# A change to a kernel

A Trainium2 kernel in raw Bass. Each change is traced through the code before it is run; then its result is given, and at the end why.

## The inputs

The reference program's inputs, by name, type and shape:

~~~text
x: float32 [2, 128, 256]
ctx_2048: float32 [2, 2048, 256]
mask_BxS2_bk0: bool [2, 2048]
L0_attn_in_proj_w: float32 [256, 1024]
L0_attn_conv_w: float32 [512, 1, 4]
L0_attn_conv_b: float32 [512]
L0_attn_x_proj_w: float32 [512, 160]
L0_attn_dt_proj_w: float32 [128, 512]
L0_attn_dt_proj_b: float32 [512]
L0_attn_out_proj_w: float32 [512, 256]
L0_attn_A_log: float32 [512, 16]
L0_attn_D_param: float32 [512]
L0_ffn_gate_w: float32 [16, 256]
L0_ffn_w13: float32 [16, 352, 256]
L0_ffn_w2: float32 [16, 256, 176]
L0_ffn_sw13: float32 [704, 256]
L0_ffn_sw2: float32 [256, 352]
~~~

## The kernel

This version passes the check below. Parts that the changes do not touch are left out, as marked.

~~~python
from contextlib import ExitStack
import concourse.bass as bass
from concourse import mybir
F32 = mybir.dt.float32
BF16 = mybir.dt.bfloat16
U8 = mybir.dt.uint8
ALU = mybir.AluOpType
ACT = mybir.ActivationFunctionType
AX = mybir.AxisListType
def build(nc, x, ctx_t, ctx_n, mask, in_w, chan, x_w, dt_w, out_w, gate_w, w13, w2, out):
    P = 128
    B, T, D = x.shape
    KEYS = ctx_n.shape[1]
    KD = D // P
    KB = KEYS // 512
    C = out_w.shape[0]
    CT = C // P
    R = dt_w.shape[0]
    N = (x_w.shape[1] - R) // 2
    TAPS = 4
    E = gate_w.shape[1]
    PAIRS = w13.shape[0]
    I = w13.shape[3] // 2
    TOPK = 6
    HC = [(0, P), (P, P), (2 * P, 2 * I - 2 * P)]
    SCALE = float(D) ** -0.5
    LN_EPS, RMS_EPS = 1e-5, 1e-6
    MASKED = -1e30
    NBC = 2 * N * T // 512
    with ExitStack() as ctx:
# ... lines 31 to 34 left out
        def sem(name):
            return ctx.enter_context(nc.semaphore(name))
        work = psum("work", [P, 4, 512])
        tr_ps = psum("tr_ps", [P, 512])
        xt_ps = psum("xt_ps", [P, 512])
        tok_ps = psum("tok_ps", [P, 512])
        acc_ps = psum("acc_ps", [P, 512])
# ... lines 42 to 47 stand in the diff
        ctx_len = KD * KEYS
        def ctxT_sb(b):
            return big[:, 2 * b * ctx_len:(2 * b + 1) * ctx_len].rearrange("p (c k) -> p c k", c=KD)
        def ctxN_sb(b):
            return big[:, (2 * b + 1) * ctx_len:(2 * b + 2) * ctx_len].rearrange("p (c d) -> p c d", d=D)
        def w13_sb(p):
            n = KD * 4 * I
            return big[:, p * n:(p + 1) * n].rearrange("p (c e i) -> p c e i", c=KD, e=2)
        def w2_off(p):
            return w13_len + (PAIRS - 1 - p) * 3 * D
        def w2_sb(p):
            return big[:, w2_off(p):w2_off(p) + 3 * D].rearrange("p (c d) -> p c d", c=3)
        inw_sb = sb("inw_sb", [P, KD, 2 * C])
        xw_sb = sb("xw_sb", [P, CT, R + 2 * N])
        dtw_sb = sb("dtw_sb", [P, C])
# ... lines 63 to 66 left out
        half_sb = sb("half_sb", [P, CT, TAPS + 1])
        negA_sb = sb("negA_sb", [P, CT, N])
        ones_bf = sb("ones_bf", [1, P], BF16)
        ident = sb("ident", [P, P])
        ident_bf = sb("ident_bf", [P, P], BF16)
        pick = sb("pick", [3 * 2 * N, 2 * N], BF16)
# ... lines 73 to 83 left out
        xT_sb = sb("xT_sb", [P, B, KD, T])
        probs = sb("probs", [P, 2, KEYS])
        p_sb = probs[:, 0, :]
        pT_sb = probs[:, 1, :].rearrange("p (c t) -> p c t", t=T)
        bc0 = sb("bc0", [P, 2 * N * T])
        bc_sb = [bc0[:, :], probs[:, :, :].rearrange("p a k -> p (a k)")]
        mx4 = sb("mx4", [P, B, KB])
# ... lines 91 to 97 left out
        hpad = sb("hpad", [P, CT, T + TAPS - 1])
        cg = sb("cg", [P, CT, T])
        th = sb("th", [P, CT, T])
        thg = sb("thg", [P, CT, T])
        z_sb = sb("z_sb", [P, CT, T])
        u_sb = sb("u_sb", [P, B, CT, T])
# ... lines 104 to 108 left out
        rr = sb("rr", [P, B, 3])
        dtn = sb("dtn", [P, R])
        dtT = sb("dtT", [P, T])
        bcn = sb("bcn", [P, 2, N])
        bcr = sb("bcr", [P, 2, N])
        parts = sb("parts", [P, 3, 2, N], BF16)
        partsT = sb("partsT", [3 * 2 * N, T], BF16)
        dA = sb("dA", [P, 2, N, T])
        st = sb("st", [P, 2, N, T])
        mask_u8 = st[0:1, 0].rearrange("p n t -> p (n t)")[:, 0:B * KEYS // 4].bitcast(U8)
        y_sb = sb("y_sb", [P, T])
# ... lines 120 to 124 left out
        mask_sb = ffn_buf[0:1, 0:B * KEYS // 2].bitcast(BF16)
# ... lines 126 to 136 left out
        cw = sb("cw", [P, B, E + 2])
        ld_x, ld_mask, ld_inw, ld_chan = sem("ld_x"), sem("ld_mask"), sem("ld_inw"), sem("ld_chan")
# ... lines 139 to 156 stand in the diff
                tke_ready tkr_ready cw_ready cw_const sentinel
                gu_ready tg_ready t1_ready hf_ready tr_ready hT_ready w2_done fin_ready""".split():
            s[name] = sem(name)
        bn_done = [sem(f"bn_done{l}") for l in range(3)]
        var_ready = [sem(f"var_ready{l}") for l in range(3)]
        ve_ready = [sem(f"ve_ready{l}") for l in range(3)]
        rstd_ready = [sem(f"rstd_ready{l}") for l in range(3)]
# ... lines 164 to 169 stand in the diff
            def load_ctx(b):
                src = ctx_t[b].rearrange("(c p) k -> p c k", p=P)
                for j in range(KB):
                    sp.dma_start(ctxT_sb(b)[:, :, j * 512:(j + 1) * 512],
                                 src[:, :, j * 512:(j + 1) * 512]).then_inc(ld_ctxT[b][j], 16)
                nat = ctx_n[b].rearrange("(c p) d -> p c d", p=P)
                half = KEYS // P // 2
                for j in range(2):
                    sp.dma_start(ctxN_sb(b)[:, j * half:(j + 1) * half, :],
                                 nat[:, j * half:(j + 1) * half, :]).then_inc(ld_ctxN[b][j], 16)
            sp.dma_start(x_sb[:, :, :], x.rearrange("b t d -> t b d")).then_inc(ld_x, 16)
            sp.dma_start(mask_u8[:, :], mask).then_inc(ld_mask, 16)
            load_ctx(0)
            sp.dma_start(inw_sb[:, :, :], in_w.rearrange("(c p) n -> p c n", p=P)).then_inc(ld_inw, 16)
            sp.dma_start(chan_sb[:, :, :], chan).then_inc(ld_chan, 16)
            sp.dma_start(xw_sb[:, :, :], x_w.rearrange("(c p) n -> p c n", p=P)).then_inc(ld_xw, 16)
            sp.dma_start(dtw_sb[:, :], dt_w).then_inc(ld_dtw, 16)
            load_ctx(1)
# ... lines 188 to 199 stand in the diff
            early2 = [p for p in range(PAIRS) if w2_off(p) >= 4 * ctx_len]
            for p in early:
# ... lines 202 to 204 left out
            sp.wait_ge(s["readout_ready"], 2)
            for p in range(PAIRS):
# ... lines 207 to 215 left out
        def _(pool):
# ... lines 217 to 223 left out
            def rsqrt_var(l, b):
                pool.wait_ge(var_ready[l], b + 1)
                g.tensor_scalar(ve[:, b, l:l + 1], mv[:, b, l, 1:2], LN_EPS, None, ALU.add).then_inc(ve_ready[l], 1)
                pool.wait_ge(ve_ready[l], b + 1)
                g.tensor_tensor(rstd[:, b, l:l + 1], ve[:, b, l:l + 1], neghalf[:, 0:1],
                                ALU.pow).then_inc(rstd_ready[l], 1)
            def rsqrt_rms(b):
                pool.wait_ge(s["ss_ready"], 3 * (b + 1))
                g.tensor_scalar(sse[:, b, :], ss[:, b, :], RMS_EPS, None, ALU.add).then_inc(s["sse_ready"], 1)
                pool.wait_ge(s["sse_ready"], b + 1)
                g.tensor_tensor(rr[:, b, :], sse[:, b, :], neghalf[:, :], ALU.pow).then_inc(s["rr_ready"], 1)
# ... lines 235 to 244 stand in the diff
            rsqrt_var(0, 0)
# ... lines 246 to 260 stand in the diff
            a = nc.scalar
            def xT_copy(l, b):
                act.wait_ge(xT_psum[l], b + 1)
                a.copy(xT_sb[:, b].rearrange("p c t -> p (c t)"), xt_ps[:, 0:D]).then_inc(xT_ready[l], 1)
            def softmax_exp(b):
                act.wait_ge(s["nm_ready"], b + 1)
                for j in range(KB):
                    a.activation(p_sb[:, j * 512:(j + 1) * 512], work[:, j, :], ACT.Exp, bias=nm[:, b:b + 1],
                                 scale=SCALE, accum_out=sum4[:, b, j:j + 1]).then_inc(s["probs_ready"], 1)
# ... lines 270 to 307 stand in the diff
                    act.wait_ge(s["dt_ready"], b + 1)
                if k >= 2:
                    act.wait_ge(s["scan_done"], k - 1)
                for n in range(N):
                    last = a.activation(dA[:, k % 2, n, 1:T], dt_sb[:, b, i, 1:T], ACT.Exp,
                                        scale=negA_sb[:, i, n:n + 1])
                last.then_inc(s["dA_ready"], 1)
            def gate_exp(b):
                act.wait_ge(s["nlg_ready"], b + 1)
                a.activation(ex[:, :], lg_ps, ACT.Exp, bias=nlg[:, b:b + 1],
                             accum_out=exs[:, :]).then_inc(s["ex_ready"], 1)
            def ffn_tanh(b, p):
                for e in range(2):
                    k = 2 * (PAIRS * b + p) + e
# ... lines 322 to 324 left out
                    a.activation(tg[:, k % 4, :], work[:, k % 4, 0:I], ACT.Tanh, scale=0.5).then_inc(s["tg_ready"], 1)
            def hT_copy(b, p):
                k = PAIRS * b + p
                act.wait_ge(s["tr_ready"], k + 1)
                if k >= 2:
                    act.wait_ge(s["w2_done"], k - 1)
                a.copy(hT[:, k % 2, 0:2 * P], tr_ps[:, 0:2 * P]).then_inc(s["hT_ready"], 1)
# ... lines 332 to 366 stand in the diff
            decays(1, 1)
            ffn_tanh(0, 0)
            for p in range(1, PAIRS):
# ... lines 370 to 373 left out
            hT_copy(0, PAIRS - 1)
            xT_copy(2, 1)
# ... lines 376 to 380 left out
            hT_copy(1, PAIRS - 1)
        @block.vector
        def _(dve):
# ... lines 384 to 388 left out
            def ln_apply(l, b, src):
                if l:
                    dve.wait_ge(xT_psum[l - 1], b + 1)
# ... lines 392 to 401 stand in the diff
                v.tensor_scalar(nm[:, b:b + 1], mx[:, b:b + 1], -SCALE, None, ALU.mult).then_inc(s["nm_ready"], 1)
                v.tensor_scalar(valid[:, b:b + 1], mx[:, b:b + 1], 0.1 * MASKED, None,
                                ALU.is_gt).then_inc(s["valid_ready"], 1)
            def pT_copy(b, j):
                dve.wait_ge(s["pT_psum"], KB * b + j + 1)
                v.tensor_copy(probs[:, 1, j * 512:(j + 1) * 512], work[:, j, :]).then_inc(s["pT_dve"], 1)
            def attn_sums(b):
                dve.wait_ge(s["probs_ready"], KB * (b + 1))
                v.reduce_sum(rsum[:, b:b + 1], sum4[:, b, :], AX.X).then_inc(s["sum_done"], 1)
# ... lines 411 to 414 left out
                v.tensor_tensor(rvalid[:, b:b + 1], rinv[:, b:b + 1], valid[:, b:b + 1],
                                ALU.mult).then_inc(s["rvalid_ready"], 1)
            def residual1(b):
                dve.wait_ge(s["readout_ready"], b + 1)
                dve.wait_ge(s["rvalid_ready"], b + 1)
                v.scalar_tensor_tensor(out=x1_sb[:, b, :], in0=ro_ps, scalar=rvalid[:, b:b + 1],
                                       in1=x_sb[:, b, :], op0=ALU.mult, op1=ALU.add).then_inc(s["x1_ready"], 1)
                dve.wait_ge(s["x1_ready"], b + 1)
                ln_stats(1, b, x1_sb[:, b, :])
# ... lines 424 to 452 stand in the diff
                v.tensor_copy(parts[:, 0], bcn[:, :, :]).then_inc(s["part0"], 1)
                dve.wait_ge(s["part0"], b + 1)
                v.tensor_tensor(bcr[:, :, :], bcn[:, :, :], parts[:, 0], ALU.subtract).then_inc(s["rest1"], 1)
                dve.wait_ge(s["rest1"], b + 1)
                v.tensor_copy(parts[:, 1], bcr[:, :, :]).then_inc(s["part1"], 1)
                dve.wait_ge(s["part1"], b + 1)
# ... lines 459 to 479 stand in the diff
                dve.wait_ge(s["q_ready"], b + 1)
                dve.wait_ge(s["ln_ready"], b + 1)
                v.tensor_tensor(dt_sb[:, b], z_sb[:, :, :], th[:, :, :], ALU.add).then_inc(s["dt_ready"], 1)
                dve.wait_ge(s["dt_ready"], b + 1)
                v.tensor_tensor(dtu_sb[:, b], dt_sb[:, b], u_sb[:, b], ALU.mult).then_inc(s["dtu_ready"], 1)
            def scan(b, i):
                k = CT * b + i
                cm = bc_sb[b][:, N * T:2 * N * T]
                flat = st[:, k % 2].rearrange("p n t -> p (n t)")
                dve.wait_ge(s["dA_ready"], k + 1)
                dve.wait_ge(s["dBu_ready"], k + 1)
                v.tensor_tensor_scan(flat, dA[:, k % 2].rearrange("p n t -> p (n t)"), flat, 0.0,
# ... lines 492 to 508 stand in the diff
            def residual2(b):
                dve.wait_ge(s["op_ready"], b + 1)
                v.tensor_tensor(x2_sb[:, b, :], op_ps, x1_sb[:, b, :], ALU.add).then_inc(s["x2_ready"], 1)
# ... lines 512 to 514 left out
            def route(b):
                dve.wait_ge(s["lg_ready"], b + 1)
                v.tensor_reduce(nlg[:, b:b + 1], lg_ps, AX.X, ALU.max, negate=True).then_inc(s["nlg_ready"], 1)
# ... lines 518 to 539 left out
            def ffn_h(b, p):
                if p == 0:
                    dve.wait_ge(s["cw_ready"], b + 1)
                k0 = 2 * (PAIRS * b + p)
                for k in (k0, k0 + 1):
                    dve.wait_ge(s["tg_ready"], k + 1)
                    v.scalar_tensor_tensor(out=tg[:, k % 4, :], in0=tg[:, k % 4, :], scalar=1.0,
                                           in1=work[:, k % 4, 0:I], op0=ALU.add, op1=ALU.mult)\
                        .then_inc(s["t1_ready"], 1)
                if k0 >= 4:
                    dve.wait_ge(s["tr_ready"], k0 // 2 - 1)
                for k in (k0, k0 + 1):
                    e = k - k0
                    dve.wait_ge(s["t1_ready"], k + 1)
                    v.scalar_tensor_tensor(out=h_sb[:, (k0 // 2) % 2, e * I:(e + 1) * I], in0=tg[:, k % 4, :],
                                           scalar=cw[:, b, 2 * p + e:2 * p + e + 1],
                                           in1=work[:, k % 4, I:2 * I], op0=ALU.mult, op1=ALU.mult)\
                        .then_inc(s["hf_ready"], 1)
            def finish(b):
                dve.wait_ge(s["w2_done"], PAIRS * (b + 1))
                v.tensor_tensor(fin_sb[:, b, :], acc_ps[:, b * D:(b + 1) * D], x2_sb[:, b, :],
                                ALU.add).then_inc(s["fin_ready"], 1)
            v.memset(ones_bf[:, :], 1.0).then_inc(s["ones_ready"], 1)
            v.memset(hpad[:, :, 0:TAPS - 1], 0.0).then_inc(s["pads_ready"], 1)
# ... lines 564 to 570 left out
            ln_stats(0, 1, x_sb[:, 1, :])
# ... lines 572 to 579 stand in the diff
            v.tensor_tensor(tmp_pick[:, :], ident[0:3 * Q, 0:Q], ident[0:3 * Q, Q:2 * Q],
                            ALU.add).then_inc(s["pick_half"], 1)
# ... lines 582 to 588 stand in the diff
            dve.wait_ge(ld_chan, 16)
            v.tensor_scalar(half_sb[:, :, :], chan_sb[:, :, 0:TAPS + 1], 0.5, None, ALU.mult)\
                .then_inc(s["half_ready"], 1)
# ... lines 592 to 629 stand in the diff
            residual2(1)
            finish(0)
            route(1)
            for p in range(PAIRS):
                ffn_h(1, p)
            finish(1)
        @block.tensor
        def _(pe):
            t_ = nc.tensor
            def xT(l, b):
                pe.wait_ge(xn_ready[l], b + 1)
                if l == 0 and b == 0:
                    pe.wait_ge(s["ident_ready"], 1)
# ... lines 643 to 720 stand in the diff
                pe.wait_ge(ld_outw, 16)
                for i in range(CT):
                    last = t_.matmul(op_ps, sg_sb[:, b, i, :], outw_sb[:, i, :], start=(i == 0), stop=(i == CT - 1))
                last.then_inc(s["op_ready"], 1)
            def router(b):
                xT(2, b)
                pe.wait_ge(xT_ready[2], b + 1)
                pe.wait_ge(ld_gw, 16)
# ... lines 729 to 747 stand in the diff
                    pe.wait_ge(s["hT_ready"], 2 * k)
# ... lines 749 to 756 stand in the diff
                    last = t_.matmul(acc_ps[:, b * D:(b + 1) * D], hT[0:m, k % 2, c * P:(c + 1) * P],
# ... lines 758 to 780 stand in the diff
    import concourse.bacc as bacc
    from concourse.bass_utils import run_bass_kernel_spmd as run
    a = {k: np.asarray(v) for k, v in inputs.items()}
    C = a["L0_attn_out_proj_w"].shape[0]
# ... lines 785 to 788 left out
    E, I2, D = a["L0_ffn_w13"].shape
    I = I2 // 2
    sw13 = a["L0_ffn_sw13"].reshape(2, 2, I, D).transpose(1, 0, 2, 3).reshape(2, I2, D)
    w13 = np.concatenate([a["L0_ffn_w13"], sw13], axis=0).reshape(-1, 2, I2, D).transpose(0, 3, 1, 2)
# ... lines 793 to 807 left out
~~~

## The check

Each version is built for the chip and then run in the instruction-level simulator with its race detector on. The run must end, and the outputs must be finite and agree with the reference within bounds. A version can fail by a data race, a semaphore race, a deadlock, NaN or inf, wrong values, a read of memory that it has not written, or a refusal by the build. The simulator fills memory that was never written with NaN and refuses most reads of bytes that still belong to an earlier tile.

## Change 1, to the kernel above

~~~diff
--- before.py
+++ after.py
@@ -42,6 +42,13 @@
         ro_ps = tok_ps[:, 0:D]
         op_ps = tok_ps[:, D:2 * D]
         lg_ps = xt_ps[:, 256:256 + E]
+        xp_ps = xt_ps[:, D:D + R + 2 * N]
+        h_ps = acc_ps
+        z_ps = acc_ps
+        gate_ps = tr_ps
+        dtT_ps = tr_ps[:, 0:T]
+        partsT_ps = tr_ps[0:6 * N, T:T + T // 2].bitcast(BF16)
+        bc_ps = [tr_ps, acc_ps]
         w13_len = PAIRS * KD * 4 * I
         w2_len = PAIRS * 3 * D
         big = sb("big", [P, w13_len + w2_len])
@@ -139,18 +146,17 @@
         ld_xw, ld_dtw, ld_outw, ld_gw = sem("ld_xw"), sem("ld_dtw"), sem("ld_outw"), sem("ld_gw")
         ld_ctxT = [[sem(f"ld_ctxT{b}{j}") for j in range(KB)] for b in range(B)]
         ld_ctxN = [[sem(f"ld_ctxN{b}{j}") for j in range(2)] for b in range(B)]
-        ld_w13 = [sem(f"ld_w13_{p}") for p in range(PAIRS)]
-        ld_w2 = [sem(f"ld_w2_{p}") for p in range(PAIRS)]
+        ld_ffn = [sem(f"ld_ffn{p}") for p in range(PAIRS)]
         stored = sem("stored")
         s = {}
         for name in """zeroed ident_ready ident_bf_ready pick_half pick_ready mask_ready ones_ready consts_ready
                 half_ready A_exp A_ready pads_ready dA0_ready
                 scores_ready max4_done max_done nm_ready valid_ready probs_ready pT_psum pT_act pT_dve
                 readout_ready sum_done rinv_done rvalid_ready x1_ready
-                h_ready gate_ready hpad_ready tap_act tap_done tanh_h u_ready tanh_g sg_ready
+                h_ready gate_ready hpad_ready tap0_done tap_done tanh_h u_ready tanh_g sg_ready
                 xp_ready ss_ready sse_ready rr_ready dtn_ready bcn_ready part0 rest1 part1 part2
                 dtT_psum dtT_ready partsT_psum partsT_ready z_psum z_ready abs_ready e_ready w_ready nc_ready
-                ln_ready q_ready dt_ready dtu_ready bc_psum bcB_ready bcC_ready
+                ln_ready q_ready dt_ready dtu_ready bc_psum bc_even bc_odd y_psum
                 dA_ready dBu_ready scan_done mulC_done y_ready y2_ready yg_ready
                 op_ready x2_ready
                 lg_ready nlg_ready ex_ready exr_ready sc_ready v8_ready v8s_ready tks_ready rep_ready chosen_ready
@@ -164,6 +170,16 @@
         xn_ready = [sem(f"xn_ready{l}") for l in range(3)]
         xT_psum = [sem(f"xT_psum{l}") for l in range(3)]
         xT_ready = [sem(f"xT_ready{l}") for l in range(3)]
+        on_pe = [True] * CT + [False] * CT
+        def state_used(eng, k):
+            if on_pe[k]:
+                eng.wait_ge(s["y_psum"], sum(on_pe[:k + 1]))
+            else:
+                eng.wait_ge(s["y_ready"], k + 1 - sum(on_pe[:k + 1]))
+        def bc_copied(eng, b, n):
+            eng.wait_ge(s["bc_even"], NBC // 2 * b + (n + 1) // 2)
+            if n > 1:
+                eng.wait_ge(s["bc_odd"], NBC // 2 * b + n // 2)
         block = ctx.enter_context(nc.Block())
         @block.sync
         def _(sp):
@@ -188,12 +204,12 @@
             sp.dma_start(outw_sb[:, :, :], out_w.rearrange("(c p) n -> p c n", p=P)).then_inc(ld_outw, 16)
             sp.dma_start(gw_sb[:, :, :], gate_w.rearrange("(c p) n -> p c n", p=P)).then_inc(ld_gw, 16)
             def load_w13(p):
-                sp.dma_start(w13_sb(p), w13[p].rearrange("(c k) e i -> k c e i", k=P)).then_inc(ld_w13[p], 16)
+                sp.dma_start(w13_sb(p), w13[p].rearrange("(c k) e i -> k c e i", k=P)).then_inc(ld_ffn[p], 16)
             def load_w2(p):
                 rows = w2[p * 2 * I:(p + 1) * 2 * I, :]
                 sp.dma_start(w2_sb(p)[:, 0:2, :],
-                             rows[0:2 * P, :].rearrange("(c k) d -> k c d", k=P)).then_inc(ld_w2[p], 16)
-                sp.dma_start(w2_sb(p)[0:HC[2][1], 2, :], rows[2 * P:2 * I, :]).then_inc(ld_w2[p], 16)
+                             rows[0:2 * P, :].rearrange("(c k) d -> k c d", k=P)).then_inc(ld_ffn[p], 16)
+                sp.dma_start(w2_sb(p)[0:HC[2][1], 2, :], rows[2 * P:2 * I, :]).then_inc(ld_ffn[p], 16)
             sp.wait_ge(s["readout_ready"], 1)
             n13 = KD * 4 * I
             early = [p for p in range(PAIRS) if (p + 1) * n13 <= 2 * ctx_len]
@@ -235,10 +251,10 @@
             def inputs(b, i):
                 if i == 0:
                     pool.wait_ge(s["dtu_ready"], b + 1)
-                    pool.wait_ge(s["bcB_ready"], NBC // 2 * (b + 1))
+                    bc_copied(pool, b, NBC // 2)
                 k = CT * b + i
                 if k >= 2:
-                    pool.wait_ge(s["y_ready"], k - 1)
+                    state_used(pool, k - 2)
                 bm = bc_sb[b][:, 0:N * T].rearrange("p (n t) -> p n t", n=N)
                 g.tensor_tensor(st[:, k % 2], bm, dtu_sb[:, b, i:i + 1, :].to_broadcast([P, N, T]),
                                 ALU.mult).then_inc(s["dBu_ready"], 1)
@@ -246,15 +262,17 @@
             rsqrt_var(0, 1)
             rsqrt_var(1, 0)
             rsqrt_rms(0)
+            rsqrt_var(1, 1)
             inputs(0, 0)
             inputs(0, 1)
+            rsqrt_rms(1)
             inputs(0, 2)
-            rsqrt_var(1, 1)
             inputs(0, 3)
-            rsqrt_rms(1)
+            inputs(1, 0)
+            inputs(1, 1)
             rsqrt_var(2, 0)
-            for i in range(CT):
-                inputs(1, i)
+            inputs(1, 2)
+            inputs(1, 3)
             rsqrt_var(2, 1)
         @block.scalar
         def _(act):
@@ -270,38 +288,35 @@
             def pT_copy(b, j):
                 act.wait_ge(s["pT_psum"], KB * b + j + 1)
                 a.copy(probs[:, 1, j * 512:(j + 1) * 512], work[:, j, :]).then_inc(s["pT_act"], 1)
-            def front(b):
-                act.wait_ge(s["hpad_ready"], b + 1)
-                act.wait_ge(s["half_ready"], 1)
-                for i in range(CT):
-                    a.activation(cg[:, i, :], hpad[:, i, TAPS - 1:], ACT.Identity,
-                                 scale=half_sb[:, i, TAPS - 1:TAPS],
-                                 bias=half_sb[:, i, TAPS:TAPS + 1]).then_inc(s["tap_act"], 1)
+            def gate_tanh(b):
+                if b:
+                    act.wait_ge(s["dt_ready"], b)
                 act.wait_ge(s["gate_ready"], b + 1)
-                a.activation(thg[:, :, :].rearrange("p c t -> p (c t)"), work[:, 1, :], ACT.Tanh,
+                a.activation(thg[:, :, :].rearrange("p c t -> p (c t)"), gate_ps[:, :], ACT.Tanh,
                              scale=0.5).then_inc(s["tanh_g"], 1)
+            def conv_tanh(b):
                 act.wait_ge(s["tap_done"], (TAPS - 1) * CT * (b + 1))
                 a.activation(th[:, :, :], cg[:, :, :], ACT.Tanh).then_inc(s["tanh_h"], 1)
             def squares(b):
                 act.wait_ge(s["xp_ready"], b + 1)
                 for k, (lo, n) in enumerate([(0, R), (R, N), (R + N, N)]):
-                    a.activation(z_sb[:, 0, 0:n], work[:, 2, lo:lo + n], ACT.Square, scale=float(n) ** -0.5,
+                    a.activation(z_sb[:, k, 0:n], xp_ps[:, lo:lo + n], ACT.Square, scale=float(n) ** -0.5,
                                  accum_out=ss[:, b, k:k + 1]).then_inc(s["ss_ready"], 1)
-                    act.wait_ge(s["ss_ready"], 3 * b + k + 1)
             def dt_side(b):
                 act.wait_ge(s["dtT_psum"], b + 1)
-                a.copy(dtT[:, :], work[:, 2, 256:256 + T]).then_inc(s["dtT_ready"], 1)
-            def softplus(b):
+                a.copy(dtT[:, :], dtT_ps).then_inc(s["dtT_ready"], 1)
+            def softplus_exp(b):
                 act.wait_ge(s["z_ready"], b + 1)
                 a.activation(th[:, :, :], z_sb[:, :, :], ACT.Abs).then_inc(s["abs_ready"], 1)
                 act.wait_ge(s["abs_ready"], b + 1)
                 a.activation(thg[:, :, :], th[:, :, :], ACT.Exp, scale=-1.0).then_inc(s["e_ready"], 1)
+            def softplus_ln(b):
                 act.wait_ge(s["w_ready"], b + 1)
                 a.activation(th[:, :, :], cg[:, :, :], ACT.Ln).then_inc(s["ln_ready"], 1)
-            def c_copy(b, j):
-                act.wait_ge(s["bc_psum"], NBC * b + NBC // 2 + j + 1)
-                lo = (NBC // 2 + j) * 512
-                a.copy(bc_sb[b][:, lo:lo + 512], work[:, j, :]).then_inc(s["bcC_ready"], 1)
+            def bc_copy(b, j):
+                act.wait_ge(s["bc_psum"], NBC * b + j + 1)
+                a.copy(bc_sb[b][:, j * 512:(j + 1) * 512], bc_ps[j % 2][:, :])\
+                    .then_inc(s["bc_odd" if j % 2 else "bc_even"], 1)
             def decays(b, i):
                 k = CT * b + i
                 if i == 0:
@@ -332,35 +347,40 @@
                 m = HC[2][1]
                 a.copy(hT[0:m, k % 2, 2 * P:3 * P], tr_ps[0:m, 2 * P:3 * P]).then_inc(s["hT_ready"], 1)
             xT_copy(0, 0)
+            xT_copy(0, 1)
             softmax_exp(0)
             pT_copy(0, 0)
             pT_copy(0, 2)
             act.wait_ge(ld_chan, 16)
             a.activation(negA_sb[:, :, :], chan_sb[:, :, TAPS + 3:NCH], ACT.Exp).then_inc(s["A_exp"], 1)
             xT_copy(1, 0)
-            front(0)
+            gate_tanh(0)
+            conv_tanh(0)
+            softmax_exp(1)
             squares(0)
             dt_side(0)
-            softplus(0)
+            softplus_exp(0)
+            pT_copy(1, 0)
+            for j in (1, 3, 5):
+                bc_copy(0, j)
+            softplus_ln(0)
+            bc_copy(0, 7)
+            pT_copy(1, 2)
             act.wait_ge(s["A_ready"], 1)
             act.wait_ge(s["dA0_ready"], 2)
             decays(0, 0)
-            for j in range(4):
-                c_copy(0, j)
-            xT_copy(0, 1)
+            xT_copy(1, 1)
+            gate_tanh(1)
             decays(0, 1)
-            softmax_exp(1)
-            pT_copy(1, 0)
-            pT_copy(1, 2)
-            xT_copy(1, 1)
-            front(1)
+            conv_tanh(1)
             squares(1)
+            dt_side(1)
             decays(0, 2)
-            dt_side(1)
-            softplus(1)
+            softplus_exp(1)
+            softplus_ln(1)
+            for j in range(NBC):
+                bc_copy(1, j)
             decays(0, 3)
-            for j in range(4):
-                c_copy(1, j)
             decays(1, 0)
             xT_copy(2, 0)
             gate_exp(0)
@@ -392,10 +412,10 @@
                 dve.wait_ge(rstd_ready[l], b + 1)
                 v.tensor_scalar(xn_sb[:, b, :], src, mv[:, b, l, 0:1], rstd[:, b, l:l + 1],
                                 ALU.subtract, ALU.mult).then_inc(xn_ready[l], 1)
-            def score_max(b):
-                for j in range(KB):
-                    dve.wait_ge(s["scores_ready"], KB * b + j + 1)
-                    v.reduce_max(mx4[:, b, j:j + 1], work[:, j, :], AX.X).then_inc(s["max4_done"], 1)
+            def bank_max(b, j):
+                dve.wait_ge(s["scores_ready"], KB * b + j + 1)
+                v.reduce_max(mx4[:, b, j:j + 1], work[:, j, :], AX.X).then_inc(s["max4_done"], 1)
+            def row_max(b):
                 dve.wait_ge(s["max4_done"], KB * (b + 1))
                 v.reduce_max(mx[:, b:b + 1], mx4[:, b, :], AX.X).then_inc(s["max_done"], 1)
                 dve.wait_ge(s["max_done"], b + 1)
@@ -424,29 +444,33 @@
                 ln_apply(1, b, x1_sb[:, b, :])
             def conv(b):
                 dve.wait_ge(s["h_ready"], b + 1)
-                v.tensor_copy(hpad[:, :, TAPS - 1:], work[:, 0, :].rearrange("p (c t) -> p c t", c=CT))\
+                v.tensor_copy(hpad[:, :, TAPS - 1:], h_ps[:, :].rearrange("p (c t) -> p c t", c=CT))\
                     .then_inc(s["hpad_ready"], 1)
                 dve.wait_ge(s["hpad_ready"], b + 1)
-                dve.wait_ge(s["tap_act"], CT * (b + 1))
+                for i in range(CT):
+                    v.tensor_scalar(cg[:, i, :], hpad[:, i, TAPS - 1:], half_sb[:, i, TAPS - 1:TAPS],
+                                    half_sb[:, i, TAPS:TAPS + 1], ALU.mult, ALU.add).then_inc(s["tap0_done"], 1)
                 for k in range(TAPS - 1):
                     for i in range(CT):
                         if k:
                             dve.wait_ge(s["tap_done"], CT * ((TAPS - 1) * b + k - 1) + i + 1)
+                        else:
+                            dve.wait_ge(s["tap0_done"], CT * b + i + 1)
                         v.scalar_tensor_tensor(out=cg[:, i, :], in0=hpad[:, i, k:k + T],
                                                scalar=half_sb[:, i, k:k + 1], in1=cg[:, i, :],
                                                op0=ALU.mult, op1=ALU.add).then_inc(s["tap_done"], 1)
                 dve.wait_ge(s["tanh_g"], b + 1)
                 v.scalar_tensor_tensor(out=sg_sb[:, b].rearrange("p c t -> p (c t)"),
                                        in0=thg[:, :, :].rearrange("p c t -> p (c t)"), scalar=1.0,
-                                       in1=work[:, 1, :], op0=ALU.add, op1=ALU.mult).then_inc(s["sg_ready"], 1)
+                                       in1=gate_ps[:, :], op0=ALU.add, op1=ALU.mult).then_inc(s["sg_ready"], 1)
                 dve.wait_ge(s["tanh_h"], b + 1)
                 v.scalar_tensor_tensor(out=u_sb[:, b], in0=th[:, :, :], scalar=1.0, in1=cg[:, :, :],
                                        op0=ALU.add, op1=ALU.mult).then_inc(s["u_ready"], 1)
             def normed(b):
                 dve.wait_ge(s["rr_ready"], b + 1)
-                v.tensor_scalar(dtn[:, :], work[:, 2, 0:R], rr[:, b, 0:1], None, ALU.mult)\
+                v.tensor_scalar(dtn[:, :], xp_ps[:, 0:R], rr[:, b, 0:1], None, ALU.mult)\
                     .then_inc(s["dtn_ready"], 1)
-                v.tensor_tensor(bcn[:, :, :], work[:, 2, R:R + 2 * N].rearrange("p (a n) -> p a n", a=2),
+                v.tensor_tensor(bcn[:, :, :], xp_ps[:, R:R + 2 * N].rearrange("p (a n) -> p a n", a=2),
                                 rr[:, b, 1:3].unsqueeze(2).to_broadcast([P, 2, N]),
                                 ALU.mult).then_inc(s["bcn_ready"], 1)
                 dve.wait_ge(s["bcn_ready"], b + 1)
@@ -459,21 +483,23 @@
                 v.tensor_tensor(parts[:, 2], bcr[:, :, :], parts[:, 1], ALU.subtract).then_inc(s["part2"], 1)
             def partsT_copy(b):
                 dve.wait_ge(s["partsT_psum"], b + 1)
-                v.tensor_copy(partsT[:, :], tr_ps[0:6 * N, 0:T // 2].bitcast(BF16)).then_inc(s["partsT_ready"], 1)
+                v.tensor_copy(partsT[:, :], partsT_ps).then_inc(s["partsT_ready"], 1)
             def dt_bias(b):
                 dve.wait_ge(s["z_psum"], b + 1)
-                v.tensor_tensor(z_sb[:, :, :], work[:, 3, :].rearrange("p (c t) -> p c t", c=CT),
+                v.tensor_tensor(z_sb[:, :, :], z_ps[:, :].rearrange("p (c t) -> p c t", c=CT),
                                 chan_sb[:, :, TAPS + 1:TAPS + 2].to_broadcast([P, CT, T]),
                                 ALU.add).then_inc(s["z_ready"], 1)
-            def b_copy(b, j):
+            def bc_copy(b, j):
                 dve.wait_ge(s["bc_psum"], NBC * b + j + 1)
-                v.tensor_copy(bc_sb[b][:, j * 512:(j + 1) * 512], work[:, j, :]).then_inc(s["bcB_ready"], 1)
-            def softplus(b):
+                v.tensor_copy(bc_sb[b][:, j * 512:(j + 1) * 512], bc_ps[j % 2][:, :])\
+                    .then_inc(s["bc_odd" if j % 2 else "bc_even"], 1)
+            def softplus_w(b):
                 dve.wait_ge(s["e_ready"], b + 1)
                 v.tensor_scalar(cg[:, :, :], thg[:, :, :], 1.0, None, ALU.add).then_inc(s["w_ready"], 1)
                 dve.wait_ge(s["w_ready"], b + 1)
                 v.scalar_tensor_tensor(out=thg[:, :, :], in0=cg[:, :, :], scalar=-1.0, in1=thg[:, :, :],
                                        op0=ALU.add, op1=ALU.subtract).then_inc(s["nc_ready"], 1)
+            def softplus_sum(b):
                 dve.wait_ge(s["nc_ready"], b + 1)
                 v.scalar_tensor_tensor(out=z_sb[:, :, :], in0=z_sb[:, :, :], scalar=0.0, in1=thg[:, :, :],
                                        op0=ALU.max, op1=ALU.subtract).then_inc(s["q_ready"], 1)
@@ -492,17 +518,21 @@
                                      ALU.mult, ALU.add).then_inc(s["scan_done"], 1)
                 dve.wait_ge(s["scan_done"], k + 1)
                 if i == 0:
-                    dve.wait_ge(s["bcC_ready"], NBC // 2 * (b + 1))
+                    bc_copied(dve, b, NBC)
                 v.tensor_tensor(flat, flat, cm, ALU.mult).then_inc(s["mulC_done"], 1)
-                dve.wait_ge(s["mulC_done"], k + 1)
-                if k:
+                if not on_pe[k]:
+                    dve.wait_ge(s["mulC_done"], k + 1)
                     dve.wait_ge(s["y2_ready"], k)
-                v.reduce_sum(y_sb[:, :], st[:, k % 2].rearrange("p n t -> p t n"), AX.X).then_inc(s["y_ready"], 1)
-                dve.wait_ge(s["y_ready"], k + 1)
+                    v.reduce_sum(y_sb[:, :], st[:, k % 2].rearrange("p n t -> p t n"), AX.X)\
+                        .then_inc(s["y_ready"], 1)
+            def gated(b, i):
+                k = CT * b + i
+                state_used(dve, k)
                 if k:
                     dve.wait_ge(s["yg_ready"], k)
                 v.scalar_tensor_tensor(out=y2_sb[:, :], in0=u_sb[:, b, i], scalar=chan_sb[:, i, TAPS + 2:TAPS + 3],
-                                       in1=y_sb[:, :], op0=ALU.mult, op1=ALU.add).then_inc(s["y2_ready"], 1)
+                                       in1=work[:, i, 0:T] if on_pe[k] else y_sb[:, :],
+                                       op0=ALU.mult, op1=ALU.add).then_inc(s["y2_ready"], 1)
                 dve.wait_ge(s["y2_ready"], k + 1)
                 v.scalar_tensor_tensor(out=sg_sb[:, b, i], in0=y2_sb[:, :], scalar=0.5, in1=sg_sb[:, b, i],
                                        op0=ALU.mult, op1=ALU.mult).then_inc(s["yg_ready"], 1)
@@ -572,8 +602,9 @@
             ln_apply(0, 0, x_sb[:, 0, :])
             ln_apply(0, 1, x_sb[:, 1, :])
             dve.wait_ge(ld_mask, 16)
-            v.tensor_scalar(mask_sb[:, :], mask_u8[:, :], 1.0, -MASKED, ALU.subtract, ALU.mult)\
-                .then_inc(s["mask_ready"], 1)
+            for b in range(B):
+                v.tensor_scalar(mask_sb[:, b * KEYS:(b + 1) * KEYS], mask_u8[:, b * KEYS:(b + 1) * KEYS],
+                                1.0, -MASKED, ALU.subtract, ALU.mult).then_inc(s["mask_ready"], 1)
             dve.wait_ge(s["ident_ready"], 1)
             v.tensor_copy(ident_bf[:, :], ident[:, :]).then_inc(s["ident_bf_ready"], 1)
             Q = 2 * N
@@ -582,7 +613,9 @@
             dve.wait_ge(s["pick_half"], 1)
             v.tensor_tensor(pick[:, :], tmp_pick[:, :], ident[0:3 * Q, 2 * Q:3 * Q],
                             ALU.add).then_inc(s["pick_ready"], 1)
-            score_max(0)
+            for j in range(KB):
+                bank_max(0, j)
+            row_max(0)
             pT_copy(0, 1)
             pT_copy(0, 3)
             attn_sums(0)
@@ -592,38 +625,49 @@
             dve.wait_ge(s["A_exp"], 1)
             v.tensor_scalar(negA_sb[:, :, :], negA_sb[:, :, :], -1.0, None, ALU.mult).then_inc(s["A_ready"], 1)
             residual1(0)
+            bank_max(1, 0)
+            bank_max(1, 1)
             dve.wait_ge(s["half_ready"], 1)
             dve.wait_ge(s["pads_ready"], 1)
             conv(0)
+            bank_max(1, 2)
+            bank_max(1, 3)
+            row_max(1)
             normed(0)
             partsT_copy(0)
             dt_bias(0)
-            for j in range(4):
-                b_copy(0, j)
-            softplus(0)
-            scan(0, 0)
-            score_max(1)
-            scan(0, 1)
             pT_copy(1, 1)
+            bc_copy(0, 0)
+            softplus_w(0)
+            bc_copy(0, 2)
+            softplus_sum(0)
+            bc_copy(0, 4)
+            bc_copy(0, 6)
             pT_copy(1, 3)
             attn_sums(1)
             residual1(1)
+            scan(0, 0)
             conv(1)
+            gated(0, 0)
             normed(1)
             partsT_copy(1)
+            scan(0, 1)
+            dt_bias(1)
+            softplus_w(1)
+            softplus_sum(1)
+            gated(0, 1)
             scan(0, 2)
-            dt_bias(1)
-            for j in range(4):
-                b_copy(1, j)
-            softplus(1)
+            gated(0, 2)
             scan(0, 3)
+            gated(0, 3)
             residual2(0)
             dve.wait_ge(s["sentinel"], 2)
             dve.wait_ge(s["cw_const"], 1)
             route(0)
             for i in range(CT):
+                ffn_h(0, 2 * i)
                 scan(1, i)
-                ffn_h(0, 2 * i)
+                gated(1, i)
                 ffn_h(0, 2 * i + 1)
             for p in range(2 * CT, PAIRS):
                 ffn_h(0, p)
@@ -643,78 +687,97 @@
                 for c in range(KD):
                     last = t_.transpose(xt_ps[:, c * P:(c + 1) * P], xn_sb[:, b, c * P:(c + 1) * P], ident[:, :])
                 last.then_inc(xT_psum[l], 1)
-            def attention(b):
-                xT(0, b)
-                pe.wait_ge(xT_ready[0], b + 1)
-                pe.wait_ge(s["mask_ready"], 1)
-                pe.wait_ge(s["ones_ready"], 1)
+            def scores(b, j):
+                if j == 0:
+                    pe.wait_ge(xT_ready[0], b + 1)
                 if b:
-                    pe.wait_ge(s["bcC_ready"], NBC // 2 * b)
-                for j in range(KB):
-                    pe.wait_ge(ld_ctxT[b][j], 16)
-                    for c in range(KD):
-                        t_.matmul(work[:, j, :], xT_sb[:, b, c, :], ctxT_sb(b)[:, c, j * 512:(j + 1) * 512],
-                                  start=(c == 0), stop=False)
-                    lo = b * KEYS + j * 512
-                    t_.matmul(work[:, j, :], ones_bf[:, :], mask_sb[:, lo:lo + 512],
-                              start=False, stop=True).then_inc(s["scores_ready"], 1)
-                for j in range(KB):
-                    pe.wait_ge(s["probs_ready"], KB * b + j + 1)
-                    for c in range(4):
-                        lo = j * 512 + c * P
-                        last = t_.transpose(work[:, j, c * P:(c + 1) * P], p_sb[:, lo:lo + P], ident[:, :])
-                    last.then_inc(s["pT_psum"], 1)
-                for j in range(KB):
-                    pe.wait_ge(s["pT_dve" if j % 2 else "pT_act"], KB // 2 * b + j // 2 + 1)
-                    pe.wait_ge(ld_ctxN[b][j // 2], 16)
-                    for c in range(4 * j, 4 * j + 4):
-                        last = t_.matmul(ro_ps, pT_sb[:, c, :], ctxN_sb(b)[:, c, :],
-                                         start=(c == 0), stop=(c == 4 * KB - 1))
-                last.then_inc(s["readout_ready"], 1)
-            def front(b):
+                    pe.wait_ge(s["pT_dve" if j % 2 else "pT_act"], KB // 2 * (b - 1) + j // 2 + 1)
+                pe.wait_ge(ld_ctxT[b][j], 16)
+                for c in range(KD):
+                    t_.matmul(work[:, j, :], xT_sb[:, b, c, :], ctxT_sb(b)[:, c, j * 512:(j + 1) * 512],
+                              start=(c == 0), stop=False)
+                if j == 0:
+                    pe.wait_ge(s["mask_ready"], b + 1)
+                    pe.wait_ge(s["ones_ready"], 1)
+                lo = b * KEYS + j * 512
+                t_.matmul(work[:, j, :], ones_bf[:, :], mask_sb[:, lo:lo + 512],
+                          start=False, stop=True).then_inc(s["scores_ready"], 1)
+            def transposes(b, j):
+                pe.wait_ge(s["probs_ready"], KB * b + j + 1)
+                for c in range(4):
+                    lo = j * 512 + c * P
+                    last = t_.transpose(work[:, j, c * P:(c + 1) * P], p_sb[:, lo:lo + P], ident[:, :])
+                last.then_inc(s["pT_psum"], 1)
+            def readout(b, c0, n):
+                if c0 == 0 and b:
+                    pe.wait_ge(s["x1_ready"], b)
+                for c in range(c0, c0 + n):
+                    j = c // 4
+                    if c % 4 == 0:
+                        pe.wait_ge(s["pT_dve" if j % 2 else "pT_act"], KB // 2 * b + j // 2 + 1)
+                        pe.wait_ge(ld_ctxN[b][j // 2], 16)
+                    last = t_.matmul(ro_ps, pT_sb[:, c, :], ctxN_sb(b)[:, c, :],
+                                     start=(c == 0), stop=(c == 4 * KB - 1))
+                if c0 + n == 4 * KB:
+                    last.then_inc(s["readout_ready"], 1)
+            def in_proj(b):
                 xT(1, b)
                 pe.wait_ge(xT_ready[1], b + 1)
                 pe.wait_ge(ld_inw, 16)
-                for half, ready in ((0, "h_ready"), (1, "gate_ready")):
+                if b:
+                    bc_copied(pe, b - 1, NBC)
+                for half, dst, ready in ((0, h_ps, "h_ready"), (1, gate_ps, "gate_ready")):
                     for i in range(CT):
                         for c in range(KD):
                             lo = half * C + i * P
-                            last = t_.matmul(work[:, half, i * T:(i + 1) * T], inw_sb[:, c, lo:lo + P],
+                            last = t_.matmul(dst[:, i * T:(i + 1) * T], inw_sb[:, c, lo:lo + P],
                                              xT_sb[:, b, c, :], start=(c == 0), stop=(c == KD - 1))
                     last.then_inc(s[ready], 1)
+            def x_proj(b):
+                if not b:
+                    pe.wait_ge(xT_ready[0], B)
                 pe.wait_ge(s["u_ready"], b + 1)
                 pe.wait_ge(ld_xw, 16)
                 for i in range(CT):
-                    last = t_.matmul(work[:, 2, 0:R + 2 * N], u_sb[:, b, i, :], xw_sb[:, i, :],
-                                     start=(i == 0), stop=(i == CT - 1))
+                    last = t_.matmul(xp_ps, u_sb[:, b, i, :], xw_sb[:, i, :], start=(i == 0), stop=(i == CT - 1))
                 last.then_inc(s["xp_ready"], 1)
+            def turn(b):
                 pe.wait_ge(s["dtn_ready"], b + 1)
-                pe.wait_ge(s["bcn_ready"], b + 1)
-                t_.transpose(work[:, 2, 256:256 + T], dtn[:, :], ident[:, :]).then_inc(s["dtT_psum"], 1)
+                pe.wait_ge(s["sg_ready"], b + 1)
+                t_.transpose(dtT_ps, dtn[:, :], ident[:, :]).then_inc(s["dtT_psum"], 1)
                 pe.wait_ge(s["part2"], b + 1)
                 pe.wait_ge(s["ident_bf_ready"], 1)
-                t_.transpose(tr_ps[0:6 * N, 0:T // 2].bitcast(BF16), parts[:, :, :, :].rearrange("p a b n -> p (a b n)"),
+                pe.wait_ge(s["dtT_ready"], b + 1)
+                t_.transpose(partsT_ps, parts[:, :, :, :].rearrange("p a b n -> p (a b n)"),
                              ident_bf[:, :]).then_inc(s["partsT_psum"], 1)
+            def dt_proj(b):
                 pe.wait_ge(s["dtT_ready"], b + 1)
                 pe.wait_ge(ld_dtw, 16)
                 for i in range(CT):
-                    last = t_.matmul(work[:, 3, i * T:(i + 1) * T], dtw_sb[:, i * P:(i + 1) * P], dtT[:, :],
+                    last = t_.matmul(z_ps[:, i * T:(i + 1) * T], dtw_sb[:, i * P:(i + 1) * P], dtT[:, :],
                                      start=True, stop=True)
                 last.then_inc(s["z_psum"], 1)
-                pe.wait_ge(s["partsT_ready"], b + 1)
-                pe.wait_ge(s["pick_ready"], 1)
-                pe.wait_ge(s["sg_ready"], b + 1)
-                for j in range(NBC):
-                    if j == 3:
-                        pe.wait_ge(s["z_ready"], b + 1)
-                    if j >= 4:
-                        pe.wait_ge(s["bcB_ready"], NBC // 2 * b + j - 3)
-                    for q in range(4):
-                        n = 4 * j + q
-                        last = t_.matmul(work[:, j % 4, q * T:(q + 1) * T],
-                                         pick[:, n:n + 1].to_broadcast([3 * 2 * N, P]), partsT[:, :],
-                                         start=True, stop=True)
-                    last.then_inc(s["bc_psum"], 1)
+            def spread(b, j):
+                if j == 0:
+                    pe.wait_ge(s["partsT_ready"], b + 1)
+                    pe.wait_ge(s["pick_ready"], 1)
+                if j == 1:
+                    pe.wait_ge(s["z_ready"], b + 1)
+                if j >= 2:
+                    pe.wait_ge(s["bc_odd" if j % 2 else "bc_even"], NBC // 2 * b + j // 2)
+                for q in range(4):
+                    n = 4 * j + q
+                    last = t_.matmul(bc_ps[j % 2][:, q * T:(q + 1) * T],
+                                     pick[:, n:n + 1].to_broadcast([3 * 2 * N, P]), partsT[:, :],
+                                     start=True, stop=True)
+                last.then_inc(s["bc_psum"], 1)
+            def sum_states(b, i):
+                k = CT * b + i
+                pe.wait_ge(s["mulC_done"], k + 1)
+                for n in range(N):
+                    last = t_.matmul(work[:, i, 0:T], ident[:, :], st[:, k % 2, n, :],
+                                     start=(n == 0), stop=(n == N - 1))
+                last.then_inc(s["y_psum"], 1)
             def out_proj(b):
                 pe.wait_ge(s["yg_ready"], CT * (b + 1))
                 pe.wait_ge(s["x1_ready"], B)
@@ -729,19 +792,19 @@
                 for c in range(KD):
                     last = t_.matmul(lg_ps, xT_sb[:, b, c, :], gw_sb[:, c, :], start=(c == 0), stop=(c == KD - 1))
                 last.then_inc(s["lg_ready"], 1)
-            def gate_up(b, p):
-                pe.wait_ge(ld_w13[p], 16)
-                for e in range(2):
+            def gate_up(b, p, *es):
+                pe.wait_ge(ld_ffn[p], 48)
+                for e in es or range(2):
                     k = 2 * (PAIRS * b + p) + e
                     if k >= 4:
                         pe.wait_ge(s["hf_ready"], k - 3)
                     else:
-                        pe.wait_ge(s["bcC_ready"], NBC // 2 * B)
+                        pe.wait_ge(s["yg_ready"], CT)
                     for c in range(KD):
                         last = t_.matmul(work[:, k % 4, 0:2 * I], xT_sb[:, b, c, :], w13_sb(p)[:, c, e, :],
                                          start=(c == 0), stop=(c == KD - 1))
                     last.then_inc(s["gu_ready"], 1)
-            def down(b, p):
+            def turn_h(b, p):
                 k = PAIRS * b + p
                 pe.wait_ge(s["hf_ready"], 2 * k + 2)
                 if k:
@@ -749,8 +812,10 @@
                 for c, (lo, m) in enumerate(HC):
                     last = t_.transpose(tr_ps[0:m, c * P:c * P + T], h_sb[:, k % 2, lo:lo + m], ident[:, :])
                 last.then_inc(s["tr_ready"], 1)
+            def down(b, p):
+                k = PAIRS * b + p
                 pe.wait_ge(s["hT_ready"], 2 * k + 2)
-                pe.wait_ge(ld_w2[p], 32)
+                pe.wait_ge(ld_ffn[p], 48)
                 if p == 0 and b:
                     pe.wait_ge(s["fin_ready"], b)
                 for c, (lo, m) in enumerate(HC):
@@ -758,23 +823,56 @@
                                      w2_sb(p)[0:m, c, :], start=(p == 0 and c == 0),
                                      stop=(p == PAIRS - 1 and c == 2))
                 last.then_inc(s["w2_done"], 1)
-            attention(0)
-            front(0)
-            attention(1)
-            front(1)
+            xT(0, 0)
+            scores(0, 0)
+            xT(0, 1)
+            for j in range(1, KB):
+                scores(0, j)
+            for j in range(KB):
+                transposes(0, j)
+            readout(0, 0, 4 * KB)
+            scores(1, 0)
+            scores(1, 1)
+            in_proj(0)
+            scores(1, 2)
+            scores(1, 3)
+            x_proj(0)
+            turn(0)
+            for j in range(KB):
+                transposes(1, j)
+            dt_proj(0)
+            for j in range(NBC):
+                spread(0, j)
+                readout(1, 2 * j, 2)
+            in_proj(1)
+            sum_states(0, 0)
+            x_proj(1)
+            turn(1)
+            dt_proj(1)
+            sum_states(0, 1)
+            for j in range(NBC):
+                spread(1, j)
+            sum_states(0, 2)
+            sum_states(0, 3)
             out_proj(0)
             router(0)
             gate_up(0, 0)
             for p in range(1, PAIRS):
-                gate_up(0, p)
+                gate_up(0, p, 0)
+                turn_h(0, p - 1)
+                gate_up(0, p, 1)
                 down(0, p - 1)
+            turn_h(0, PAIRS - 1)
             down(0, PAIRS - 1)
             out_proj(1)
             router(1)
             gate_up(1, 0)
             for p in range(1, PAIRS):
-                gate_up(1, p)
+                gate_up(1, p, 0)
+                turn_h(1, p - 1)
+                gate_up(1, p, 1)
                 down(1, p - 1)
+            turn_h(1, PAIRS - 1)
             down(1, PAIRS - 1)
 def kernel(**inputs):
     import numpy as np
~~~

### Trace

1. The hunks, in order.
- PSUM names: `h_ps`, `z_ps` are `acc_ps`; `gate_ps`, `dtT_ps`, `partsT_ps` lie in `tr_ps`; `xp_ps` lies in `xt_ps`; `bc_ps = [tr_ps, acc_ps]`.
- Semaphores: `ld_w13` and `ld_w2` become `ld_ffn`; `bc_even`, `bc_odd`, `y_psum`, `tap0_done` are new.
- `on_pe`, `state_used`, `bc_copied` are new.
- Sync: all three loads of a pair increment `ld_ffn[p]`.
- Pool: `inputs` waits by the helpers, new order.
- ACT: `front` is split, the first tap leaves, `bc_copy` is new, new order.
- DVE: `score_max` is split, first tap moves in, `gated` is split off, mask in two halves, new order.
- PE: attention and front are split into pieces and interleaved; `sum_states`, `turn_h` are new.

2. Constants. `work` has four banks and the printed calls use j = 0..3, so KB = 4. `bc_copy(0, 7)` and four copies per parity give NBC = 8. `readout(1, 2 * j, 2)` over eight trips covers c = 0..15, which equals 4 * KB = 16. CT = 4, since `z_ps[:, i * T:(i + 1) * T]` fills 512 columns with T = 128.

3. Is `ld_ffn` ambiguous with three DMAs on one semaphore? Both waits ask for 48, which is the full total of 3 × 16. The Trainium skill's page on DMA warns that an intermediate value does not tell which bytes landed; 48 is not intermediate, so this closes.

4. Is `xt_ps` safe for `xp_ps`? `x_proj(0)` waits `xT_ready[0]` at B and `in_proj(0)` waited `xT_ready[1]` at 1, so no ACT read of that bank is open. The next writer, `xT(1, 1)`, follows `turn(0)`, which waits `dtn_ready` and `part2`; the squares came before through `ss_ready` and `rr_ready`. Ordered.

5. Is `tr_ps` safe? `turn(0)` waits `sg_ready` at 1, and the `sg` op waited `tanh_g`, so both readers of `gate_ps` are done. The `partsT_ps` transpose waits `dtT_ready`. `spread(0, 0)` waits `partsT_ready`. Ordered.

6. Is `acc_ps` safe? `h_ps` is copied to `hpad` before `u_ready`, which leads to `dtT_ready` and `dt_proj`. `spread(0, 1)` waits `z_ready`. For j >= 2 the wait is the parity's semaphore at j // 2: j = 2 needs `bc_even` 1, j = 5 needs `bc_odd` 2, j = 7 needs `bc_odd` 3. Each is the preceding copy out of the same bank. Ordered.

7. Can the copies' semaphores be met by the wrong engine? In batch 0 `bc_even` is raised by DVE and `bc_odd` by ACT. Batch 1 is all ACT, and `in_proj(1)` waits `bc_copied(pe, 0, 8)`, that is 4 and 4, before `spread(1, 0)`. The two batches are ordered.

8. Scratch buffers. `gate_tanh(1)` waits `dt_ready` at 1 before overwriting `thg`, and ACT's later `conv_tanh(1)` and `squares(1)` follow in its queue, covering `th` and `z_sb`. The three squares use distinct `z_sb[:, k, 0:n]`, so dropping the wait between them leaves no overlap. `conv(1)` overwrites `cg` after `softplus_sum(0)` waited `ln_ready`. These close.

9. State sums. `st[:, k % 2]` is rewritten by Pool after `state_used(pool, k - 2)`: k = 2 needs `y_psum` 1, k = 5 needs 4, k = 6 needs `y_ready` 1. `sum_states(0, i)` writes `work` bank i after every `readout(1, ...)` wait on the copies from those banks. `gate_up` waits `yg_ready` at 4. No conflict appears.

10. Does the new interleaving make progress? The early part first. DVE runs `residual1(0)`, two `bank_max(1, .)`, `conv(0)`, two more, `row_max(1)`. PE supplies `scores(1, 0)`, `scores(1, 1)`, `in_proj(0)`, then `scores(1, 2)`, `scores(1, 3)`. ACT runs `gate_tanh(0)`, `conv_tanh(0)`, then `softmax_exp(1)`. Each wait is met by work earlier in its own or another queue.

11. PE then reaches `for j in range(NBC): spread(0, j); readout(1, 2 * j, 2)`. The readout waits where `c % 4 == 0`, on `KB // 2 * b + j // 2 + 1` with its own j = c // 4.
- Trip 0: c = 0, `pT_act` >= 3.
- Trip 2: c = 4, `pT_dve` >= 3.
- Trip 4: c = 8, inner j = 2, `pT_act` >= 2 + 1 + 1 = 4.
- Trip 6: c = 12, `pT_dve` >= 4.

12. Who raises `pT_act` to 4? Only ACT's `pT_copy`, in the order (0, 0), (0, 2), (1, 0), (1, 2). The fourth is `pT_copy(1, 2)`. ACT's order is `pT_copy(1, 0)`, then `for j in (1, 3, 5): bc_copy(0, j)`, `softplus_ln(0)`, `bc_copy(0, 7)`, and only then `pT_copy(1, 2)`.

13. What does `bc_copy(0, 5)` need? `act.wait_ge(s["bc_psum"], NBC * b + j + 1)` is 6, so `spread(0, 5)` must finish. On PE, trip 4 issues `spread(0, 4)`, bringing `bc_psum` to 5, and then stops in `readout(1, 8, 2)` at `pT_act` >= 4, whose value is 3. `spread(0, 5)` is the next trip and lies behind that wait. Does another queue raise either semaphore? DVE's copies of odd j raise `pT_dve`, and `bc_psum` is raised only in `spread`. So PE waits for ACT's `pT_copy(1, 2)`, and ACT waits for PE's `spread(0, 5)`.

14. Could ACT pass that point by reordering? These are explicit waits in one instruction stream, and the Trainium skill's PSUM page calls the ScalarE queue strict FIFO; TensorE's only reordering is a weight load pulled ahead, not a skipped wait. The cycle holds on every schedule.

15. The rest, briefly. DVE's `softplus_sum(0)` waits `ln_ready` behind the same ACT stall, so DVE stops too. Its `pT_copy(1, 3)` after `bc_copy(0, 6)` would fit trip 6, since c = 12 follows `spread(0, 6)`.

16. Weighing: the bank reuse and scratch reuse traced before the stall are ordered. The crossing of `readout(1, 8, 2)` with `bc_copy(0, 5)` is certain, independent of timing, and comes before any output of batch 0 is finished. The forecast is that the run stops with PE at `pT_act` 4 and ACT at `bc_psum` 6.

Verdict before the run: it deadlocks (chance of passing: 3 in 100).

### Result

The version deadlocked.

~~~text
DeadlockException: Deadlock detected!
simulate(): machine quiescent with 19 timeline(s) still parked — deadlock:
  core 0 I-1327: parked on SemWait { wait: SyncWait { sync_type: semaphore, id: 150, ant_name: Some("pT_act"), wait_mode: sem_ge_imm, wait_value: Some(4), wait_reg: None }, receive_overhead_ns: 12 }
  core 0 I-132: parked on SemWait { wait: SyncWait { sync_type: semaphore, id: 230, ant_name: Some("var_ready1"), wait_mode: sem_ge_imm, wait_value: Some(2), wait_reg: None }, receive_overhead_ns: 35 }
  core 0 I-212: parked on SemWait { wait: SyncWait { sync_type: semaphore, id: 190, ant_name: Some("bc_psum"), wait_mode: sem_ge_imm, wait_value: Some(6), wait_reg: None }, receive_overhead_ns: 8 }
  core 0 I-719: parked on SemWait { wait: SyncWait { sync_type: semaphore, id: 186, ant_name: Some("ln_ready"), wait_mode: sem_ge_imm, wait_value: Some(1), wait_reg: None }, receive_overhead_ns: 7 }
[cut]
~~~

## Trying a fix

Steps 11 to 13 found this: I-1327 is parked on `pT_act` at 4 in `readout(1, 8, 2)`, I-212 on `bc_psum` at 6 in `bc_copy(0, 5)`. The repair puts `pT_copy(1, 2)` directly after `pT_copy(1, 0)`; the message is cut.

~~~diff
--- before.py
+++ after.py
@@ -362,9 +362,9 @@
             softplus_exp(0)
             pT_copy(1, 0)
+            pT_copy(1, 2)
             for j in (1, 3, 5):
                 bc_copy(0, j)
             softplus_ln(0)
             bc_copy(0, 7)
-            pT_copy(1, 2)
             act.wait_ge(s["A_ready"], 1)
             act.wait_ge(s["dA0_ready"], 2)
~~~

`pT_copy(1, 2)` needs `pT_psum` at 7, which PE supplies before `dt_proj(0)`. Then `spread(0, 5)` releases `bc_copy(0, 5)`, `softplus_ln(0)` and DVE's `bc_copy(0, 4)`; `pT_copy(1, 3)` follows `spread(0, 6)`. Semaphore totals and buffer sizes stay the same. The remaining risk is a race or an ordering fault in the later interleaving, in particular against left-out lines of the FFN loops, which the stall hid. The traced waits there close, so a pass is likely. Chance of passing: 82 in 100.

The patched version passed the check.

The run confirms the moved `pT_copy(1, 2)`: the version ends and passes, in the simulator only, as it was not run on a chip. The patch cures the fault and keeps the interleaving of `spread(0, j)` with `readout(1, 2 * j, 2)`; the cost in order is only that ACT's `bc_copy(0, j)` for j = 1, 3, 5 and 7, and `softplus_ln(0)` among them, now stand behind `pT_copy(1, 2)`. PE's readouts could move behind the spreads instead, at the loss of that interleaving. That was not run.

## Why change 1 failed

Two in-order queues need one order that satisfies both: an increment that a queue waits for must not stand behind a wait on that queue's own later work. Before the change PE finished all spreads of `front(0)` before `attention(1)`, and ACT placed every `c_copy(0, j)` before `softmax_exp(1)`, so the two sequences did not cross.

A chip would hang too: the code's waits cannot be met on any schedule, and the Trainium skill's page on hangs names an unsatisfiable set of semaphore waits as a cause.

The trace in hindsight. The forecast was right, and for the real cause. Step 13 decided it, with the arithmetic of steps 11 and 12; these three steps hold. Step 15 rightly foresaw that DVE would stop too. The trace named no second fault, and the pass of the patched version shows none. Its closures on banks and scratch buffers agree with that pass, in the simulator only. No deciding step rested on left-out lines.

To carry over. When work on one queue is interleaved trip by trip with work that waits for another queue, write out for each trip the semaphore value it needs and check that the other queue's increment does not stand behind a wait on a later trip, directly or by way of a third queue.
